# Two-layer sequence model: decay scan, convolutions, feed-forward, then Fourier mixing

A Trainium2 kernel in Tile, and a series of changes to it. Each change is traced through the code, then its result is given.

`layer0` walks each batch through generator stages: `project` and `scan` form the decayed state, `attend_and_convolve` adds its output to the input and convolves across features, `convolve_time` applies three causal taps, and feed-forward stages write `x4`; `layer1` then transforms, mixes and inverts in the frequency domain. Inside `attend_and_convolve`, `attend(i)` makes `x1` and `z` for one of 32 pairs of 128-row chunks, `convolve` sums matmuls over a pair and its neighbours in `cv`, and `add_up` gathers column sums in `st`. TensorE fills PSUM tiles of one or two banks, ScalarE runs the Gelu, Square and affine steps, VectorE most of the elementwise work, and the DMA queues of SP, ACT and GpSimd move tiles to and from DRAM. The stages of `layer0` share slots of the pools `fr`, `bk` and `rowp` and single-slot PSUM pools. The framework derives every semaphore from traced accesses and frees a slot when all traced accessors of its tile are done.

## The inputs

The reference program's inputs, by name, type and shape:

~~~text
x: float32 [4, 512, 128, 64]
L0_conv_ln_attn_g: float32 [8192]
L0_conv_ln_attn_b: float32 [8192]
L0_conv_ln_freq_g: float32 [8192]
L0_conv_ln_freq_b: float32 [8192]
L0_conv_ln_time_g: float32 [8192]
L0_conv_ln_time_b: float32 [8192]
L0_conv_Wk: float32 [8192, 64]
L0_conv_Wv: float32 [8192, 64]
L0_conv_Wr: float32 [8192, 64]
L0_conv_Wo: float32 [64, 8192]
L0_conv_w_decay: float32 [64]
L0_conv_freq_W: float32 [64, 64, 3]
L0_conv_freq_b: float32 [64]
L0_conv_time_W: float32 [8192, 1, 3]
L0_conv_time_b: float32 [8192]
L0_conv_time_ln_g: float32 [8192]
L0_conv_time_ln_b: float32 [8192]
L0_conv_ffn_W1: float32 [64, 256]
L0_conv_ffn_b1: float32 [256]
L0_conv_ffn_W2: float32 [256, 64]
L0_conv_ffn_b2: float32 [64]
L1_conv_w_real: float32 [64, 128, 128]
L1_conv_w_imag: float32 [64, 128, 128]
~~~

## The kernel

This version passes the check below. Parts that the changes do not touch are left out, as marked.

~~~python
from contextlib import ExitStack
import numpy as np
import concourse.bass as bass
import concourse.tile as tile
from concourse import mybir
from concourse.masks import make_identity
from concourse._compat import with_exitstack
F32 = mybir.dt.float32
AF = mybir.ActivationFunctionType
ALU = mybir.AluOpType
PSUM = bass.MemoryType.PSUM
DRAM = bass.MemoryType.DRAM
P = 128
T = 512
NF = 128
H = 64
D = NF * H
NCH = D // P
SL = 512
NS = D // SL
NPR = NCH // 2
NT = T // P
S = 64
FF = 4 * H
M = 128
KMA = 25
HALO = KMA // 2
TURN = 16
MODES = np.concatenate([np.arange(0, M, 4), np.arange(2, M, 4), np.arange(1, M, 2)])
IMAG = np.roll(MODES, H)
HALVES = np.arange(D).reshape(-1, 2, 2, 2, H)
HALVES[:, 1] = HALVES[:, 1, :, ::-1].copy()
HALVES = HALVES.reshape(D)
EPS = 1e-5
G1, B1, G2, B2, G3, B3, TB, G4, B4, W0, W1, W2 = range(12)
@with_exitstack
def conv_seq_kernel(
    ctx: ExitStack,
    tc: tile.TileContext,
    x: bass.AP,
    xt: bass.AP,
    vecs: bass.AP,
    wkvr: bass.AP,
# ... lines 44 to 60 left out
):
    B = x.shape[0]
    dram = ctx.enter_context(tc.tile_pool(name="dram", bufs=1, space=DRAM))
    x4 = [dram.tile([T, D], F32, tag=f"x4_{b}", name=f"x4_{b}") for b in range(B)]
    layer0(tc, dram, x, xt, vecs, wkvr, wo, wdec, wconv, fbias, w1, fb1, w2, fb2, x4)
    layer1(tc, x4, wri, dftv, dftd, dfte, idfte, idfto, avg, avgh, out)
@with_exitstack
def layer0(ctx, tc, dram, x, xt, vecs, wkvr, wo, wdec, wconv, fbias, w1, fb1, w2, fb2, x4):
    nc = tc.nc
    B = x.shape[0]
    x2d = [dram.tile([NCH, P, T], F32, tag=f"x2_{b}", name=f"x2_{b}") for b in range(B)]
    tod = [dram.tile([NCH, P, T], F32, tag=f"to_{b}", name=f"to_{b}") for b in range(B)]
    cgd = dram.tile([NCH, 2, P], F32, tag="cgd", name="cgd")
    decay = ctx.enter_context(tc.tile_pool(name="decay", bufs=1))
    fr = ctx.enter_context(tc.tile_pool(name="fr", bufs=3))
    const = ctx.enter_context(tc.tile_pool(name="const", bufs=1))
    bk = ctx.enter_context(tc.tile_pool(name="bk", bufs=2))
    rowp = ctx.enter_context(tc.tile_pool(name="rowp", bufs=1))
    tiny = ctx.enter_context(tc.tile_pool(name="tiny", bufs=2))
    ps_a = ctx.enter_context(tc.tile_pool(name="ps_a", bufs=1, space=PSUM))
    ps_c = ctx.enter_context(tc.tile_pool(name="ps_c", bufs=1, space=PSUM))
    ps_s = ctx.enter_context(tc.tile_pool(name="ps_s", bufs=1, space=PSUM))
    ps_m = ctx.enter_context(tc.tile_pool(name="ps_m", bufs=1, space=PSUM))
    ps_p = ctx.enter_context(tc.tile_pool(name="ps_p", bufs=1, space=PSUM))
    def two(pool, tag):
        return pool.tile([P, 2, SL], F32, tag=tag, name=tag)
    ident = const.tile([P, P], F32, name="ident")
    make_identity(nc, ident)
    mhalf = const.tile([P, NT], F32, name="mhalf")
    nc.gpsimd.memset(mhalf, -0.5)
    ones = const.tile([P, 32], F32, name="ones")
    nc.gpsimd.memset(ones, 1.0)
    pick = const.tile([P, 2], F32, name="pick")
    nc.gpsimd.memset(pick, 0.0)
    for q in range(4):
        nc.gpsimd.memset(pick[32 * q : 32 * q + 1, q % 2 : q % 2 + 1], 1.0 / D)
    onesd = const.tile([P, 1], F32, name="onesd")
    nc.gpsimd.memset(onesd, 1.0 / D)
    def load(name, src):
        t = const.tile(list(src.shape), F32, name=name)
        nc.scalar.dma_start(t, src)
        return t
# ... lines 103 to 109 left out
    fb2_sb = load("fb2_sb", fb2)
    sel = const.tile([P, 2, 2, S], F32, name="sel")
    for k in range(2):
        for i in range(2):
            nc.vector.tensor_copy(sel[:, k, i, :], ident[:, k * S : (k + 1) * S])
    nc.scalar.activation(dec, dec, AF.Exp)
    nc.scalar.activation(dec, dec, AF.Exp, scale=-1.0)
    decb = decay.tile([P, T], F32, name="decb")
    nc.vector.tensor_copy(decb, dec.to_broadcast([P, T]))
    cgr = const.tile([P, NPR, H], F32, name="cgr")
    at_one = const.tile([P, 2], F32, name="at_one")
    nc.vector.tensor_reduce(at_one[:, 0:1], ident.rearrange("p (q k) -> p q k", k=32)[:, :, 1], mybir.AxisListType.X, ALU.add)
    nc.vector.tensor_scalar(at_one[:, 1:2], at_one[:, 0:1], -1.0, 1.0, ALU.mult, ALU.add)
    tb_all = vec[:, TB, :]
    fix = vec[:, G3 : B3 + 1, :].rearrange("p k c -> p c k")
    AHEAD = 14
    halves = [slice(0, H), slice(H, P)]
    def neighbours(q, c):
        return (c - 1, q), (c + 1, 1 - q)
    def rows_of(q, d):
        return 1 - q if d < 0 else q
    def prepare():
        both = rowp.tile([P, SL], F32, tag="rg", name="both")[:, 0:P].rearrange("p (k c) -> p k c", k=2)
        pcs = two(ps_c, "c"), two(ps_m, "m")
        for k, v in ((0, G2), (1, B2)):
            for r in range(2):
                for q in range(2):
                    j = r if q == 0 else 1 - r
                    o, src = pcs[r][:, k, 0:NCH], vec[:, v, :]
                    at = slice(2 * q + j, NCH, 4)
                    nc.tensor.matmul(
                        o[:, at], lhsT=wc_sb[:, q, 0:P], rhs=src[:, at], start=q == 0, stop=True,
                        skip_group_check=True,
                    )
                for q in range(2):
                    j = r if q == 0 else 1 - r
                    for d, n in neighbours(q, 0):
                        first, last = 2 * q + j, 2 * q + j + NCH - 4
                        first, last = first + 4 * (first + d < 0), last - 4 * (last + d >= NCH)
                        qn = (first + d) // 2 % 2
                        rs = halves[rows_of(qn, d)]
                        nc.tensor.matmul(
                            pcs[r][halves[n], k, first : last + 1 : 4], lhsT=wc_sb[rs, qn, P:],
                            rhs=vec[rs, v, first + d : last + d + 1 : 4], start=False, stop=True,
                            skip_group_check=True,
                        )
        for r in range(2):
            for q in range(2):
                at = slice(2 * q + (r if q == 0 else 1 - r), NCH, 4)
                nc.vector.tensor_scalar_mul(both[:, 0, at], pcs[r][:, 0, at], -1.0)
                nc.vector.tensor_scalar(both[:, 1, at], pcs[r][:, 1, at], fb_sb, None, ALU.add)
        pg = two(ps_c, "c")
        nc.tensor.transpose(pg[:, 0, 0:P], both.rearrange("p k c -> p (k c)"), ident)
        cgt = rowp.tile([P, SL], F32, tag="state", name="cgt")[:, 0:P]
        nc.vector.tensor_copy(cgt, pg[:, 0, 0:P])
        for k in range(2):
            nc.scalar.dma_start(cgd[:, k, :], cgt[k * NCH : (k + 1) * NCH, :])
        cg4 = cgd.rearrange("(i j) k (h m) -> h j k i m", j=2, h=2)
        for h in range(2):
            for j in range(2):
                q = 32 * (2 * h + j)
                nc.scalar.dma_start(cgr[q : q + 2, :, :], cg4[h, j])
        t012 = rowp.tile([P, SL], F32, tag="rg", name="t012")[:, 0 : 3 * NCH].rearrange("p (k c) -> p k c", k=3)
        t0, t1, t2 = t012[:, 0, :], t012[:, 1, :], t012[:, 2, :]
        nc.vector.tensor_tensor(t0, vec[:, W0, :], vec[:, B3, :], ALU.mult)
        nc.vector.tensor_tensor(t1, vec[:, W1, :], vec[:, B3, :], ALU.mult)
        nc.vector.tensor_tensor(t1, t1, t0, ALU.add)
        nc.vector.tensor_tensor(t2, vec[:, W2, :], vec[:, B3, :], ALU.mult)
        nc.vector.tensor_tensor(t2, t2, t1, ALU.add)
        nc.vector.tensor_tensor(tb_all, vec[:, TB, :], t2, ALU.add)
        for k in (W0, W1, W2):
            nc.vector.tensor_tensor(vec[:, k, :], vec[:, k, :], vec[:, G3, :], ALU.mult)
        nc.vector.tensor_scalar_mul(fix[:, :, 0], t1, -1.0)
        nc.vector.tensor_scalar_mul(fix[:, :, 1], t0, -1.0)
    sums = {}
    def rsqrt(rs, var):
        nc.gpsimd.tensor_scalar(rs, var, EPS, None, ALU.add)
        nc.gpsimd.tensor_tensor(rs, rs, mhalf, ALU.pow)
    def cols(name):
        return tiny.tile([P, NT], F32, tag=name, name=name)
    def spread(ps, col):
        for t in range(NT):
            nc.tensor.matmul(
                ps[:, t * P : (t + 1) * P], lhsT=col[:, t : t + 1].to_broadcast([P, P]), rhs=ident,
                start=True, stop=True,
            )
    def add_up(st, i, pair, squares, first, last):
        for j in range(2):
            for k, src in ((0, pair), (1, squares)):
                q = 2 * j + k
                nc.tensor.matmul(
                    st[32 * q : 32 * q + 32, :], lhsT=ones, rhs=src[:, j, :],
                    start=first, stop=last,
                )
    def finish(st, bank, tag):
        s_sb = rowp.tile([P, SL], F32, tag="s", name="s_sb")
        nc.scalar.copy(s_sb, st)
        yield CHAIN
        pm = bank()
        for t in range(NT):
            nc.tensor.matmul(
                pm[:, 2 * t : 2 * t + 2], lhsT=s_sb[:, t * P : (t + 1) * P], rhs=pick,
                start=True, stop=True,
            )
        me = tiny.tile([P, NT, 2], F32, tag=f"me{tag}", name="me")
        nc.vector.tensor_copy(me.rearrange("p t k -> p (t k)"), pm[:, 0 : 2 * NT])
        return me[:, :, 0], me[:, :, 1]
    def moments(mean, square, tag):
        var, rs, mrs = cols(f"var{tag}"), cols(f"rs{tag}"), cols(f"mrs{tag}")
        nc.vector.tensor_tensor(var, mean, mean, ALU.mult)
        nc.vector.tensor_tensor(var, square, var, ALU.subtract)
        rsqrt(rs, var)
        nc.vector.tensor_tensor(mrs, mean, rs, ALU.mult)
        return rs, mrs
    def rows(bank, a, b, names):
        both = rowp.tile([P, 2, SL], F32, tag=names, name=names)
        for k, col in enumerate((a, b)):
            pb = bank()
            spread(pb, col)
            nc.scalar.copy(both[:, k, :], pb)
            yield CHAIN
        return both[:, 0, :], both[:, 1, :]
    def pair_of(row):
        return row.unsqueeze(1).to_broadcast([P, 2, SL])
    def load_x(b, i):
        xp = fr.tile([P, 2, SL], F32, tag="xp", name="xp")
        nc.sync.dma_start(xp, xt[b, 2 * i : 2 * i + 2].rearrange("c p t -> p c t"))
        return xp
    def spare(tag, n):
        return fr.tile([P, 2, n], F32, tag=tag, name=tag, bufs={"z": 4, "wx": 2}.get(tag, 3))
    def c_bank():
        return two(ps_c, "c")
    def of_a():
        return two(ps_a, "a")[:, 0, :]
    def of_p():
        return ps_p.tile([P, SL], F32, tag="p", name="p")
# ... lines 246 to 253 left out
    free_s = [True]
    feeding = [False]
    held = [False]
    narrowly = set()
    unscanned = [True]
    def project(b):
        pa = two(ps_m, "m") if b == 1 else two(ps_a, "a")
        held[0] = b == 1
        if b == 0:
            psum_w = ps_p.tile([P, SL], F32, tag="p", name="psum_w")
        stt = rowp.tile([P, NT, NS, 6], F32, tag="stt", name="stt")
        def token_major(i, xk):
            s, h = i // 2, i % 2 * 2
            nc.sync.dma_start(
                xk, x[b, h * P : (h + 2) * P, s * SL : (s + 1) * SL].rearrange("(t p) d -> p t d", p=P)
            )
            return xk
        def statistics(i, xk):
            s, h = i // 2, i % 2 * 2
            for t in range(2):
                stats = nc.vector.bn_stats(stt[:, h + t, s, :], xk[:, t, :])
                if b > 1:
                    tc.keep_in_program_order(stats)
        def weights(i):
            if i < NPR:
                w = spare("wx", 4 * S + SL).rearrange("p k n -> p (k n)")[:, 0 : 16 * S]
                w = w.rearrange("p (c s) -> p c s", c=4)
                nc.sync.dma_start(w, wkvr[2 * i : 2 * i + 4, :, 0 : 4 * S].rearrange("c p s -> p c s"))
                for k in range(2):
                    ws[i + k] = w[:, 2 * k : 2 * k + 2, :]
        def scale_weights(i, wq, pinned=False):
            for j in range(2):
                w = wq[:, j, 0 : 3 * S]
                scaled = nc.vector.tensor_scalar_mul(w, w, vec[:, G1, 2 * i + j : 2 * i + j + 1])
                if pinned:
                    tc.keep_in_program_order(scaled)
        ws, xps, xks = {}, {}, {}
        if b > 1:
            weights(0)
            scale_weights(0, ws[0])
            xps[0] = load_x(b, 0)
        for i in range(NPR):
            first, last = i == 0, i == NPR - 1
            if b > 1:
                xks[i] = token_major(i, two(bk, "sq" if i % 2 else "x2"))
                if i % 2 == 0:
                    weights(i + 2)
                if not last:
                    xps[i + 1] = load_x(b, i + 1)
                wq, xp = ws.pop(i), xps.pop(i)
                for k in (i - 2, NPR - 2, NPR - 1) if last else (i - 2,):
                    if k in xks:
                        statistics(k, xks.pop(k))
            else:
                if unscanned[0]:
                    wq, xk = two(fr, "x1")[:, :, 0 : 4 * S + 3], spare("z", SL)
                else:
                    both = spare("wx", 4 * S + SL)
                    wq, xk = both[:, :, 0 : 4 * S], both[:, :, 4 * S :]
                n = 4 * S + 2 * (b == 0)
                nc.sync.dma_start(wq[:, :, 0 : n], wkvr[2 * i : 2 * i + 2, :, 0 : n].rearrange("c p s -> p c s"))
                xp = load_x(b, i)
                statistics(i, token_major(i, xk))
            if b == 0:
                nc.gpsimd.memset(wq[:, :, n:], 1.0)
                for j in range(2):
                    c = 2 * i + j
                    w = wq[:, j, :]
                    nc.tensor.matmul(
                        psum_w[0 : S + 2, 0 : 4 * S + 3], lhsT=w[:, 3 * S : 4 * S + 2], rhs=w,
                        start=c == 0, stop=c == NCH - 1,
                    )
            if b < 2:
                scale_weights(i, wq)
            elif not last:
                scale_weights(i + 1, ws[i + 1], True)
            for j in range(2):
                for k in range(2):
                    nc.tensor.matmul(
                        pa[:, k, :], lhsT=wq[:, j, k * P : (k + 1) * P], rhs=xp[:, j, :],
                        start=first and j == 0, stop=last and j == 1,
                    )
                yield 1.0
        kvrg = rowp.tile([P, 2, SL], F32, tag="kvrg", name="kvrg")
        nc.scalar.copy(kvrg, pa)
        held[0] = False
        projected[b] = (kvrg, stt, psum_w) if b == 0 else (kvrg, stt)
    def scan(b):
        kvrg, stt, *left = projected.pop(b)
        bank = of_p if b == 1 else of_a
        rs, sq = cols("rs1"), cols("sq1")
        mean = cols("mean1")
        var = cols("var1")
        mv = tiny.tile([P, NT, 2], F32, tag="mv", name="mv")
        for t in range(NT):
            nc.vector.bn_aggr(mv[:, t, :], stt[:, t, :, :])
        nc.vector.tensor_copy(mean, mv[:, :, 0])
        nc.vector.tensor_tensor(sq, mean, mean, ALU.mult)
        nc.vector.tensor_tensor(sq, sq, mv[:, :, 1], ALU.add)
        nc.vector.tensor_copy(var, mv[:, :, 1])
        rsqrt(rs, var)
        if b == 0:
            psum_w, = left
            w_sb = rowp.tile([P, SL], F32, tag="rg", name="w_sb")
            nc.vector.tensor_copy(w_sb[0 : S + 2, 0 : 4 * S + 3], psum_w[0 : S + 2, 0 : 4 * S + 3])
            twice = rowp.tile([P, SL], F32, tag="state", name="twice")
# ... lines 360 to 373 left out
            gw = sums["gw"] = const.tile([P, 3], F32, name="gw")
            bw = sums["bw"] = const.tile([P, 3], F32, name="bw")
# ... lines 376 to 378 left out
            qo = sums["qo"] = const.tile([P, S + 1], F32, name="qo")
            nc.vector.tensor_copy(qo[S:P, 0:S], pq[S:P, 0:S])
            nc.vector.tensor_scalar_mul(qo[S:P, S:], pq[S:P, S + 2 :], 1.0 / D)
        gw, bw, qo = sums["gw"], sums["bw"], sums["qo"]
        rb, mb = yield from rows(bank, rs, mean, "rm" if b > 1 else "rm3")
        if b == 0:
            kv = two(fr, "x1")
        else:
            kv = spare("wx", 4 * S + SL)[:, :, 0:SL]
        for k in range(2):
            pk = bank()
# ... lines 390 to 392 left out
            )
            nc.vector.scalar_tensor_tensor(kv[:, k, :], mb, gw[:, k : k + 1], pk, ALU.mult, ALU.add)
            nc.vector.tensor_tensor(kv[:, k, :], kv[:, k, :], rb, ALU.mult)
            yield CHAIN
        pr = bank()
        nc.tensor.matmul(
# ... lines 399 to 401 left out
        rg = rowp.tile([P, SL], F32, tag="rg", name="rg")
        nc.vector.scalar_tensor_tensor(rg, mb, gw[:, 2:3], pr, ALU.mult, ALU.add)
        nc.vector.tensor_tensor(rg, rg, rb, ALU.mult)
        nc.scalar.activation(rg, rg, AF.Sigmoid, bias=bw[:, 2:3])
        nc.vector.tensor_scalar(kv[:, 1, :], kv[:, 1, :], bw[:, 1:2], None, ALU.add)
        nc.vector.scalar_tensor_tensor(kv[:, 0, :], kv[:, 0, :], bw[:, 0:1], kv[:, 1, :], ALU.add, ALU.mult)
        state = rowp.tile([P, SL], F32, tag="state", name="state")
        nc.vector.tensor_tensor_scan(state, decb, kv[:, 0, :], 0.0, ALU.mult, ALU.add)
        rst = rowp.tile([P, SL], F32, tag="rst", name="rst", bufs=2)
        nc.vector.tensor_tensor(rst, rg, state, ALU.mult)
        yield CHAIN
        pq = bank()
        nc.tensor.matmul(pq[S:P, :], lhsT=qo[S:P, 0:S], rhs=rst[S:P, :], start=True, stop=True)
        hs = rowp.tile([P, SL], F32, tag="rg", name="hs")
        nc.vector.scalar_tensor_tensor(hs[S:P, :], kvrg[S:P, 1, :], 2.0, pq[S:P, :], ALU.mult, ALU.add)
        nc.vector.tensor_tensor(hs[S:P, :], hs[S:P, :], rst[S:P, :], ALU.mult)
        yield CHAIN
        pe = bank()
        for t in range(NT):
            tt = slice(t * P, (t + 1) * P)
            nc.tensor.matmul(pe[:, t : t + 1], lhsT=rst[S:P, tt], rhs=qo[S:P, S:], start=True, stop=True)
            nc.tensor.matmul(pe[:, NT + t : NT + t + 1], lhsT=hs[S:P, tt], rhs=onesd[S:P, :], start=True, stop=True)
        mean2 = cols("mean2")
        nc.vector.tensor_tensor(mean2, pe[:, 0:NT], mean, ALU.add)
        nc.vector.tensor_tensor(sq, pe[:, NT : 2 * NT], sq, ALU.add)
        rs, mrs = moments(mean2, sq, 2)
        scanned[b] = rst, rs, mrs
        unscanned[0] = False
        yield CHAIN
    def attend_and_convolve(b):
        rst, rs, mrs = scanned.pop(b)
        rb, mb = yield from rows(of_a, rs, mrs, "rm4" if b == 1 else "rm")
        nc.vector.tensor_scalar(mb, mb, at_one[:, 1:2], at_one[:, 0:1], ALU.mult, ALU.add)
        x1s, zs, ws, waiting = {}, {}, {}, {}
        def attend(i):
            xp = load_x(b, i)
            wo_sb = fr.tile([P, P], F32, tag="wo", name="wo_sb")
            nc.sync.dma_start(wo_sb, wo[:, i, :])
            at = two(ps_a, "a")
            for j in range(2):
                js = slice(j * S, (j + 1) * S)
                nc.tensor.matmul(at[:, j, :], lhsT=wo_sb[js, :], rhs=rst[js, :], start=True, stop=True)
            x1 = x1s[i] = fr.tile([P, 2, SL], F32, tag="x1", name="x1")
            nc.vector.tensor_tensor(x1, at, xp, ALU.add)
            z = fr.tile([P, 2, SL], F32, tag="z", name="z", bufs=4)
            for j in range(2):
                zs[2 * i + j] = z[:, j, :]
            nc.vector.tensor_tensor(z, x1, pair_of(rb), ALU.mult)
        def scaled(i):
            wcs = fr.tile([P, 2, P + H], F32, tag="wcs", name="wcs")
            for j in range(2):
                c = 2 * i + j
                ws[c] = wcs[:, j, :]
                nc.scalar.mul(wcs[:, j, :], wc_sb[:, i % 2, :], vec[:, G2, c : c + 1])
        def convolve(i):
            cv = c_bank() if i % 2 or held[0] else two(ps_m, "m")
            for h in range(2):
                for j in range(2):
                    q = 32 * (2 * h + j)
                    nc.tensor.matmul(
                        cv[h * H : (h + 1) * H, j, :], lhsT=cgr[q : q + 2, i, :], rhs=mb[q : q + 2, :],
                        start=True, stop=False,
                    )
            for j in range(2):
                c = 2 * i + j
                for n, h in neighbours(i % 2, c):
                    if 0 <= n < NCH:
                        rs = halves[rows_of(n // 2 % 2, n - c)]
                        nc.tensor.matmul(
                            cv[halves[h], j, :], lhsT=ws[n][rs, P:], rhs=zs[n][rs, :], start=False, stop=False
                        )
            for j in range(2):
                c = 2 * i + j
                nc.tensor.matmul(cv[:, j, :], lhsT=ws[c][:, 0:P], rhs=zs[c], start=False, stop=True)
            nc.scalar.activation(cv, cv, AF.Gelu_apprx_tanh)
            x2 = two(bk, "x2")
            nc.vector.tensor_tensor(x2, cv, x1s.pop(i), ALU.add)
            nc.gpsimd.dma_start(x2d[b][2 * i : 2 * i + 2].rearrange("c p t -> p c t"), x2)
            sq2 = bk.tile([P, 2, SL], F32, tag="sq", name="sq2")
            nc.scalar.activation(sq2, x2, AF.Square)
            for c in (2 * i - 2, 2 * i - 1):
                zs.pop(c, None)
                ws.pop(c, None)
            if i + 2 < NPR:
                scaled(i + 2)
            waiting[i] = x2, sq2
        for i in range(NPR + 3):
            while begin[attend_and_convolve] < b + (min(i, 3) - 3) / 4:
                yield BLOCKED
            if i < 2:
                scaled(i)
            if i < NPR:
                attend(i)
                yield 1.0
            if 1 < i < NPR + 2:
                convolve(i - 2)
                yield 5.0
            while i == 3 and feeding[0]:
                yield BLOCKED
            if i == 3:
                st = ps_s.tile([P, SL], F32, tag="s", name="st")
                free_s[0] = False
            if i > 2:
                add_up(st, i - 3, *waiting.pop(i - 3), i == 3, i == NPR + 2)
                yield 1.0
            if b == 0 and i >= NPR and i < NPR + 2:
                begin[attend_and_convolve] = b + (0.25 if i == NPR else 0.75)
        begin[attend_and_convolve], free_s[0] = b + 1, True
        mean3, sq3 = yield from finish(st, of_a, 3)
        carried[b] = moments(mean3, sq3, 3)
    def fetch(tag, src, b, i):
        t = bk.tile([P, 2, SL], F32, tag=tag, name=tag, bufs=3 if tag == "kx" else 2)
        nc.sync.dma_start(t, src[b][2 * i : 2 * i + 2].rearrange("c p t -> p c t"))
        return t
    def normed(b, i, x2, xr, rb, mb, pinned=False):
        nc.sync.dma_start(x2, x2d[b][2 * i : 2 * i + 2].rearrange("c p t -> p c t"))
        first = nc.vector.tensor_tensor(xr, x2, pair_of(rb), ALU.mult)
        if pinned:
            tc.keep_in_program_order(first)
        nc.vector.tensor_tensor(xr, xr, pair_of(mb), ALU.subtract)
    def tapped(b, i, xr, to, pinned=False):
        for j in range(2):
            c = slice(2 * i + j, 2 * i + j + 1)
            nc.scalar.activation(
                to[:, j, :], xr[:, j, :], AF.Identity, bias=tb_all[:, c], scale=vec[:, W2, c]
            )
            for k, w in ((1, W1), (2, W0)):
                tap = nc.vector.scalar_tensor_tensor(
                    to[:, j, k:], xr[:, j, : SL - k], vec[:, w, c], to[:, j, k:], ALU.mult, ALU.add
                )
                if pinned and j == 0 and k == 1:
                    tc.keep_in_program_order(tap)
        cc = slice(2 * i, 2 * i + 2)
        nc.gpsimd.tensor_tensor(to[:, :, 0:2], to[:, :, 0:2], fix[:, cc, :], ALU.add)
        nc.gpsimd.dma_start(tod[b][cc].rearrange("c p t -> p c t"), to)
    def convolve_ahead(b, bank):
        rb, mb = yield from rows(bank, *carried[b], "rm3")
        ahead[b] = rb, mb
        for i in range(AHEAD):
            xr = spare("x1", SL)
            normed(b, i, xr, xr, rb, mb, True)
            yield
            tapped(b, i, xr, spare("z", SL), True)
            yield
    def convolve_time(b):
        bank = of_a if b == B - 1 else of_p
        made = AHEAD if b in ahead else 0
        moment = carried.pop(b)
        if made:
            rb, mb = ahead.pop(b)
        else:
            rb, mb = yield from rows(bank, *moment, "rm" if b == B - 1 else "rm3")
        st = bank()
        waiting, added = [], 0
        n = NPR - made
        for k in range(n + 2):
            while waiting and waiting[0][0] == k - 2:
                add_up(st, 0, *waiting.pop(0)[1:], added == 0, added == NPR - 1)
                added += 1
            if k < n:
                if b == B - 1:
                    x2, xr, to, sq = spare("xp", SL), spare("x1", SL), spare("z", SL), two(bk, "sq")
                else:
                    x2 = bk.tile([P, 2, SL], F32, tag="kx", name="x2", bufs=3)
                    xr, to = two(bk, "kd"), bk.tile([P, 2, SL], F32, tag="k3", name="to", bufs=3)
                    sq = bk.tile([P, 2, SL], F32, tag="sq4", name="sq4", bufs=2)
                normed(b, made + k, x2, xr, rb, mb, made > 0 and k < 4)
                tapped(b, made + k, xr, to)
                nc.scalar.activation(sq, to, AF.Square)
                waiting.append((k, to, sq))
                i = k * made // n
                if i != (k + 1) * made // n:
                    to = fetch("kh", tod, b, i)
                    sq = bk.tile([P, 2, SL], F32, tag="mid", name="sq5", bufs=4)
                    nc.scalar.activation(sq, to, AF.Square)
                    waiting.append((k, to, sq))
            yield 7.0 * (NPR + 2) / (n + 2)
        mean, sq = yield from finish(st, bank, 4)
        causal[b] = moments(mean, sq, 4)
    def residual(b, i):
        rb, mb = scale[b]
        x2 = fetch("kx", x2d, b, i)
        to = fetch("kh", tod, b, i)
        d = two(bk, "kd")
        nc.vector.tensor_tensor(d, to, pair_of(rb), ALU.mult)
        nc.vector.tensor_tensor(d, d, pair_of(mb), ALU.subtract)
        return x2, d
    def add_residual(b, i, x2, d):
        x3 = spare("z", SL) if b == B - 1 and i < 2 else bk.tile([P, 2, SL], F32, tag="k3", name="x3", bufs=3)
        for j in range(2):
            c = slice(2 * i + j, 2 * i + j + 1)
            tc.keep_in_program_order(nc.scalar.activation(
                d[:, j, :], d[:, j, :], AF.Identity, bias=vec[:, B4, c], scale=vec[:, G4, c]
            ))
        nc.vector.tensor_tensor(x3, d, x2, ALU.add)
        return x3
    def open_feed(b):
        last = b == B - 1
        scale[b] = yield from rows(of_a if last else of_p, *causal.pop(b), "rm3" if last else "rm4")
        opened[b] = {}
        for i in range(2):
            opened[b][i] = add_residual(b, i, *residual(b, i))
            yield CHAIN
    def feed_forward(b):
# ... lines 606 to 612 left out
        def unit():
            turn[0] ^= 1
            return two(ps_m, "m") if turn[0] else c_bank()
        def widen(i, q):
            x3 = x3s[i]
            pm = unit()
            for h in range(2):
                for j in range(2):
                    nc.tensor.matmul(
                        pm[halves[j], h, :], lhsT=w1_sb[halves[h], q * H : (q + 1) * H], rhs=x3[halves[h], j, :],
                        start=True, stop=True,
                    )
            mid = mids[i, q] = bk.tile([P, 2, SL], F32, tag="mid", name="mid", bufs=4)
            nc.scalar.activation(mid, pm, AF.Gelu_apprx_tanh, bias=fb1_sb[:, q : q + 1])
        def narrow(i, q):
            if q == 0:
                sums2[i] = of_p(), ps_s.tile([P, SL], F32, tag="s", name="pb")
# ... lines 630 to 642 left out
            else:
                x4s[i] = [bk.tile([P, SL], F32, tag="x4t", name="x4t", bufs=3) for _ in range(2)]
            for j, pa in enumerate(sums2.pop(i)):
                nc.vector.scalar_tensor_tensor(x4s[i][j], pa, fb2_sb, x3[:, j, :], ALU.add, ALU.add)
        def store(i):
# ... lines 648 to 652 left out
            if i % 2 == 0:
                obs[s] = bk.tile([P, NT, SL], F32, tag="ob", name="ob")
# ... lines 655 to 691 left out
    CHAIN = 6.0
    BLOCKED = -1.0
    def run(b, stages):
        for stage, share in stages:
            for weight in stage(b):
                if weight == CHAIN or stage is attend_and_convolve:
                    narrowly.add((stage, b))
                elif weight != BLOCKED:
                    narrowly.discard((stage, b))
                yield BLOCKED if weight == BLOCKED else weight * share / whole[stage]
            narrowly.discard((stage, b))
# ... lines 703 to 727 left out
    def nothing(b):
        yield 1.0
    J, Z, A, C, O, F = project, scan, attend_and_convolve, convolve_time, open_feed, feed_forward
# ... lines 731 to 752 left out
def layer1(ctx, tc, x4, wri, dftv, dftd, dfte, idfte, idfto, avg, avgh, out):
    nc = tc.nc
    B = len(x4)
    CG = 4
    G = 2
    dft = ctx.enter_context(tc.tile_pool(name="dft", bufs=1))
    io = ctx.enter_context(tc.tile_pool(name="io", bufs=2))
    const = ctx.enter_context(tc.tile_pool(name="const1", bufs=1))
    spec = ctx.enter_context(tc.tile_pool(name="spec", bufs=1))
    ps = ctx.enter_context(tc.tile_pool(name="ps", bufs=4, space=PSUM))
    def load(pool, eng, name, src):
        t = pool.tile(list(src.shape), F32, name=name)
        eng.dma_start(t, src)
        return t
# ... lines 767 to 773 left out
    def bank(tag):
        return ps.tile([P, SL], F32, tag=tag, name=tag)
    def by_c(row):
        return row.rearrange("p (a c l) -> p a l c", c=H, l=2)
    def by_n(row):
        return row.rearrange("p (a l c) -> p a l c", c=H, l=2)
    def evacuate(i, dst, src):
        if i % 2:
            nc.scalar.copy(dst, src)
        else:
            nc.vector.tensor_copy(dst, src)
    def slab(b, s):
        xin = io.tile([P, NT, SL], F32, tag="big", name="xin", bufs=5)
        nc.sync.dma_start(
            xin, x4[b][:, s * SL : (s + 1) * SL].rearrange("(c p) d -> p c d", p=P)
        )
        return xin
    def shifted_slab(b, s):
        xin = io.tile([P, NT, SL], F32, tag="big", name="xin", bufs=5)
        c = slice(s * SL, (s + 1) * SL)
        nc.sync.dma_start(xin[TURN:P, 0, :], x4[b][0 : P - TURN, c])
        nc.sync.dma_start(xin[0:TURN, 0, :], x4[b][T - TURN : T, c])
        nc.sync.dma_start(xin[:, 1:NT, :], x4[b][P - TURN : T - TURN, c].rearrange("(c p) d -> p c d", p=P))
        return xin
    def transform(b, xf):
        for g in range(NS // 2):
            edge = io.tile([P, SL], F32, tag="edge", name="edge")
            uv, ev, pf = [], [], []
            for k in range(2):
# ... lines 803 to 810 left out
                u = io.tile([P, 2, SL], F32, tag="uv0", name="u")
                v = io.tile([P, 2, SL], F32, tag="uv1", name="v")
                nc.vector.tensor_tensor(v, xin[:, 0:2, :], xin[:, 2:4, :], ALU.subtract)
                nc.vector.tensor_tensor(u, xin[:, 0:2, :], xin[:, 2:4, :], ALU.add)
                t = io.tile([P, 2, SL], F32, tag="ev", name="ev")
# ... lines 816 to 849 left out
    def mix(xf):
        xc = xf.rearrange("p b r (a c l) -> p b r a c l", c=H, l=2)
        for g in range(H // CG):
            w = io.tile([P, CG, 2, 2, M], F32, tag="big", name="w", bufs=5)
# ... lines 854 to 878 left out
    def invert(b, xf):
        halves = {}
        def waves(s):
# ... lines 882 to 888 left out
            even = io.tile([P, 2, SL], F32, tag="ev", name="even")
            two = io.tile([P, SL], F32, tag="even", name="two")
# ... lines 891 to 894 left out
            for i in range(2):
                pm = io.tile([P, 2, SL], F32, tag=f"uv{i}", name="pm")
# ... lines 897 to 899 left out
        def trends(s):
            c = slice(s * SL, (s + 1) * SL)
            xin = slab(b, s)
            halo = io.tile([P, SL], F32, tag="edge", name="halo")
# ... lines 904 to 925 left out
    with tc.manual_schedule(engines={nc.tensor.engine}):
        for b0 in range(0, B, G):
            xf = spec.tile([P, G, 2, D], F32, tag="xf", name="xf")
# ... lines 929 to 974 left out
    def cols(v):
        return v[HALVES].reshape(NCH, P).T
# ... lines 977 to 1013 left out
def kernel(**inputs):
# ... lines 1015 to 1020 left out
    args = [nc.dram_tensor(f"in_{n}", v.shape, F32, kind="ExternalInput").ap() for n, v in arrays.items()]
    args.append(nc.dram_tensor("out_0", (x.shape[0], T, D), F32, kind="ExternalOutput").ap())
# ... lines 1023 to 1027 left out
~~~

## The check

Each version is built for the chip and then run in the instruction-level simulator with its race detector on. The run must end, and the outputs must be finite and agree with the reference within bounds. A version can fail by a data race (a PSUM bank conflict among them), a semaphore race, a deadlock, NaN or inf, wrong values, a read of memory that it has not written, or a refusal by the build. The simulator fills memory that was never written with NaN and refuses most reads of bytes that still belong to an earlier tile. Tile gives a tile its slot at its first write; tiles of one tag take their slots in the order in which the code first writes them, while other ready work may be reordered; a deadlock over slots is found when the kernel is built.

## Change 1, to the kernel above

This one passes the check and is taken as given; some later changes start from it.

~~~diff
--- before.py
+++ after.py
@@ -116,7 +116,9 @@
     nc.scalar.activation(dec, dec, AF.Exp, scale=-1.0)
     decb = decay.tile([P, T], F32, name="decb")
     nc.vector.tensor_copy(decb, dec.to_broadcast([P, T]))
-    cgr = const.tile([P, NPR, H], F32, name="cgr")
+    cgs = [const.tile([P, P], F32, name=f"cg{k}") for k in range(3)]
+    for cg in cgs:
+        nc.gpsimd.memset(cg, 0.0)
     at_one = const.tile([P, 2], F32, name="at_one")
     nc.vector.tensor_reduce(at_one[:, 0:1], ident.rearrange("p (q k) -> p q k", k=32)[:, :, 1], mybir.AxisListType.X, ALU.add)
     nc.vector.tensor_scalar(at_one[:, 1:2], at_one[:, 0:1], -1.0, 1.0, ALU.mult, ALU.add)
@@ -164,11 +166,6 @@
         nc.vector.tensor_copy(cgt, pg[:, 0, 0:P])
         for k in range(2):
             nc.scalar.dma_start(cgd[:, k, :], cgt[k * NCH : (k + 1) * NCH, :])
-        cg4 = cgd.rearrange("(i j) k (h m) -> h j k i m", j=2, h=2)
-        for h in range(2):
-            for j in range(2):
-                q = 32 * (2 * h + j)
-                nc.scalar.dma_start(cgr[q : q + 2, :, :], cg4[h, j])
         t012 = rowp.tile([P, SL], F32, tag="rg", name="t012")[:, 0 : 3 * NCH].rearrange("p (k c) -> p k c", k=3)
         t0, t1, t2 = t012[:, 0, :], t012[:, 1, :], t012[:, 2, :]
         nc.vector.tensor_tensor(t0, vec[:, W0, :], vec[:, B3, :], ALU.mult)
@@ -313,7 +310,7 @@
                 n = 4 * S + 2 * (b == 0)
                 nc.sync.dma_start(wq[:, :, 0 : n], wkvr[2 * i : 2 * i + 2, :, 0 : n].rearrange("c p s -> p c s"))
                 xp = load_x(b, i)
-                statistics(i, token_major(i, xk))
+                token_major(i, xk)
             if b == 0:
                 nc.gpsimd.memset(wq[:, :, n:], 1.0)
                 for j in range(2):
@@ -325,6 +322,7 @@
                     )
             if b < 2:
                 scale_weights(i, wq)
+                statistics(i, xk)
             elif not last:
                 scale_weights(i + 1, ws[i + 1], True)
             for j in range(2):
@@ -432,7 +430,7 @@
         rst, rs, mrs = scanned.pop(b)
         rb, mb = yield from rows(of_a, rs, mrs, "rm4" if b == 1 else "rm")
         nc.vector.tensor_scalar(mb, mb, at_one[:, 1:2], at_one[:, 0:1], ALU.mult, ALU.add)
-        x1s, zs, ws, waiting = {}, {}, {}, {}
+        x1s, zs, ws, cvs, waiting = {}, {}, {}, {}, {}
         def attend(i):
             xp = load_x(b, i)
             wo_sb = fr.tile([P, P], F32, tag="wo", name="wo_sb")
@@ -448,19 +446,21 @@
                 zs[2 * i + j] = z[:, j, :]
             nc.vector.tensor_tensor(z, x1, pair_of(rb), ALU.mult)
         def scaled(i):
+            for j in range(2):
+                at = H * (j ^ i % 2)
+                nc.sync.dma_start(cgs[i % 3][at : at + 2, :], cgd[2 * i + j])
             wcs = fr.tile([P, 2, P + H], F32, tag="wcs", name="wcs")
             for j in range(2):
                 c = 2 * i + j
                 ws[c] = wcs[:, j, :]
                 nc.scalar.mul(wcs[:, j, :], wc_sb[:, i % 2, :], vec[:, G2, c : c + 1])
-        def convolve(i):
-            cv = c_bank() if i % 2 or held[0] else two(ps_m, "m")
-            for h in range(2):
-                for j in range(2):
-                    q = 32 * (2 * h + j)
+        def around(i):
+            cv = cvs[i] = c_bank() if i % 2 or held[0] else two(ps_m, "m")
+            for j in range(2):
+                rs = halves[j ^ i % 2]
+                for hs in halves:
                     nc.tensor.matmul(
-                        cv[h * H : (h + 1) * H, j, :], lhsT=cgr[q : q + 2, i, :], rhs=mb[q : q + 2, :],
-                        start=True, stop=False,
+                        cv[hs, j, :], lhsT=cgs[i % 3][rs, hs], rhs=mb[rs, :], start=True, stop=False
                     )
             for j in range(2):
                 c = 2 * i + j
@@ -470,14 +470,19 @@
                         nc.tensor.matmul(
                             cv[halves[h], j, :], lhsT=ws[n][rs, P:], rhs=zs[n][rs, :], start=False, stop=False
                         )
+        def convolve(i):
+            cv = cvs.pop(i)
             for j in range(2):
                 c = 2 * i + j
                 nc.tensor.matmul(cv[:, j, :], lhsT=ws[c][:, 0:P], rhs=zs[c], start=False, stop=True)
             nc.scalar.activation(cv, cv, AF.Gelu_apprx_tanh)
-            x2 = two(bk, "x2")
+            if b and i % 3 == 2:
+                both = bk.tile([P, NT, SL], F32, tag="ob", name="both")
+                x2, sq2 = both[:, 0:2, :], both[:, 2:4, :]
+            else:
+                x2, sq2 = two(bk, "x2"), two(bk, "sq")
             nc.vector.tensor_tensor(x2, cv, x1s.pop(i), ALU.add)
             nc.gpsimd.dma_start(x2d[b][2 * i : 2 * i + 2].rearrange("c p t -> p c t"), x2)
-            sq2 = bk.tile([P, 2, SL], F32, tag="sq", name="sq2")
             nc.scalar.activation(sq2, x2, AF.Square)
             for c in (2 * i - 2, 2 * i - 1):
                 zs.pop(c, None)
@@ -485,25 +490,29 @@
             if i + 2 < NPR:
                 scaled(i + 2)
             waiting[i] = x2, sq2
-        for i in range(NPR + 3):
+        late = 4 if b else 3
+        for i in range(NPR + late):
             while begin[attend_and_convolve] < b + (min(i, 3) - 3) / 4:
                 yield BLOCKED
-            if i < 2:
-                scaled(i)
-            if i < NPR:
-                attend(i)
-                yield 1.0
-            if 1 < i < NPR + 2:
-                convolve(i - 2)
-                yield 5.0
             while i == 3 and feeding[0]:
                 yield BLOCKED
             if i == 3:
                 st = ps_s.tile([P, SL], F32, tag="s", name="st")
                 free_s[0] = False
-            if i > 2:
-                add_up(st, i - 3, *waiting.pop(i - 3), i == 3, i == NPR + 2)
-                yield 1.0
+            if i < 2:
+                scaled(i)
+            if i < NPR:
+                attend(i)
+            if 1 < i < NPR + 2:
+                around(i - 2)
+            if b and i > 3:
+                yield 7.0
+            if i >= late:
+                add_up(st, i - late, *waiting.pop(i - late), i == late, i == NPR + late - 1)
+            if 1 < i < NPR + 2:
+                convolve(i - 2)
+            if not b or i <= 3:
+                yield 7.0
             if b == 0 and i >= NPR and i < NPR + 2:
                 begin[attend_and_convolve] = b + (0.25 if i == NPR else 0.75)
         begin[attend_and_convolve], free_s[0] = b + 1, True
~~~

## Change 2, on top of change 1

~~~diff
--- before.py
+++ after.py
@@ -310,7 +310,7 @@
                 n = 4 * S + 2 * (b == 0)
                 nc.sync.dma_start(wq[:, :, 0 : n], wkvr[2 * i : 2 * i + 2, :, 0 : n].rearrange("c p s -> p c s"))
                 xp = load_x(b, i)
-                token_major(i, xk)
+                statistics(i, token_major(i, xk))
             if b == 0:
                 nc.gpsimd.memset(wq[:, :, n:], 1.0)
                 for j in range(2):
@@ -322,7 +322,6 @@
                     )
             if b < 2:
                 scale_weights(i, wq)
-                statistics(i, xk)
             elif not last:
                 scale_weights(i + 1, ws[i + 1], True)
             for j in range(2):
@@ -437,8 +436,10 @@
             nc.sync.dma_start(wo_sb, wo[:, i, :])
             at = two(ps_a, "a")
             for j in range(2):
-                js = slice(j * S, (j + 1) * S)
-                nc.tensor.matmul(at[:, j, :], lhsT=wo_sb[js, :], rhs=rst[js, :], start=True, stop=True)
+                for hs in halves:
+                    nc.tensor.matmul(
+                        at[hs, j, :], lhsT=wo_sb[halves[j], hs], rhs=rst[halves[j], :], start=True, stop=True
+                    )
             x1 = x1s[i] = fr.tile([P, 2, SL], F32, tag="x1", name="x1")
             nc.vector.tensor_tensor(x1, at, xp, ALU.add)
             z = fr.tile([P, 2, SL], F32, tag="z", name="z", bufs=4)
@@ -447,8 +448,7 @@
             nc.vector.tensor_tensor(z, x1, pair_of(rb), ALU.mult)
         def scaled(i):
             for j in range(2):
-                at = H * (j ^ i % 2)
-                nc.sync.dma_start(cgs[i % 3][at : at + 2, :], cgd[2 * i + j])
+                nc.sync.dma_start(cgs[i % 3][j * H : j * H + 2, :], cgd[2 * i + j])
             wcs = fr.tile([P, 2, P + H], F32, tag="wcs", name="wcs")
             for j in range(2):
                 c = 2 * i + j
@@ -457,10 +457,10 @@
         def around(i):
             cv = cvs[i] = c_bank() if i % 2 or held[0] else two(ps_m, "m")
             for j in range(2):
-                rs = halves[j ^ i % 2]
                 for hs in halves:
                     nc.tensor.matmul(
-                        cv[hs, j, :], lhsT=cgs[i % 3][rs, hs], rhs=mb[rs, :], start=True, stop=False
+                        cv[hs, j, :], lhsT=cgs[i % 3][halves[j], hs], rhs=mb[halves[j], :],
+                        start=True, stop=False,
                     )
             for j in range(2):
                 c = 2 * i + j
@@ -476,13 +476,10 @@
                 c = 2 * i + j
                 nc.tensor.matmul(cv[:, j, :], lhsT=ws[c][:, 0:P], rhs=zs[c], start=False, stop=True)
             nc.scalar.activation(cv, cv, AF.Gelu_apprx_tanh)
-            if b and i % 3 == 2:
-                both = bk.tile([P, NT, SL], F32, tag="ob", name="both")
-                x2, sq2 = both[:, 0:2, :], both[:, 2:4, :]
-            else:
-                x2, sq2 = two(bk, "x2"), two(bk, "sq")
+            x2 = two(bk, "x2")
             nc.vector.tensor_tensor(x2, cv, x1s.pop(i), ALU.add)
             nc.gpsimd.dma_start(x2d[b][2 * i : 2 * i + 2].rearrange("c p t -> p c t"), x2)
+            sq2 = bk.tile([P, 2, SL], F32, tag="sq", name="sq2")
             nc.scalar.activation(sq2, x2, AF.Square)
             for c in (2 * i - 2, 2 * i - 1):
                 zs.pop(c, None)
@@ -490,8 +487,7 @@
             if i + 2 < NPR:
                 scaled(i + 2)
             waiting[i] = x2, sq2
-        late = 4 if b else 3
-        for i in range(NPR + late):
+        for i in range(NPR + 3):
             while begin[attend_and_convolve] < b + (min(i, 3) - 3) / 4:
                 yield BLOCKED
             while i == 3 and feeding[0]:
@@ -506,13 +502,12 @@
             if 1 < i < NPR + 2:
                 around(i - 2)
             if b and i > 3:
-                yield 7.0
-            if i >= late:
-                add_up(st, i - late, *waiting.pop(i - late), i == late, i == NPR + late - 1)
+                yield 3.0
+            if i > 2:
+                add_up(st, i - 3, *waiting.pop(i - 3), i == 3, i == NPR + 2)
             if 1 < i < NPR + 2:
                 convolve(i - 2)
-            if not b or i <= 3:
-                yield 7.0
+            yield 4.0 if b and i > 3 else 7.0
             if b == 0 and i >= NPR and i < NPR + 2:
                 begin[attend_and_convolve] = b + (0.25 if i == NPR else 0.75)
         begin[attend_and_convolve], free_s[0] = b + 1, True
~~~

The change keys the cgs rows to j alone, splits attend's matmuls by output half, drops the ob tiles, restores the earlier statistics order and gives every batch the same add_up delay. Two things are to be checked: whether around's matmuls on halves[j] and the neighbour matmuls on rs accumulate correctly in cv, and whether two slots each of x2 and sq serve convolve and project without a cycle.

`around` now starts bank `j` from rows `halves[j]`, and `scaled` loads `cgs` at `j * H`, so each product still has the right value. Each of these matmuls is 64 rows by 64 columns, and so is each neighbour matmul on `rs = halves[rows_of(n // 2 % 2, n - c)]`. For pair 0, `j` = 0, both use rows 0-63.

Pair 1 lies in `c_bank()`, since `i % 2` is 1. For `j` = 0, c = 2, the neighbour n = 1 goes to `halves[1]`; `rows_of(0, -1)` is 1, so it reads rows 64-127. The preceding write to that half of bank 0 is `around`'s own, from rows 0-63. Only the two `j` = 1 matmuls, on the other bank, stand between, and no wait does. The Trainium skill's page "PSUM — Partial Sum Buffer" says different row tiles may not write one bank and quadrant at once, and that software must order them.

`x2` and `sq` hold: pair i-4 was summed one iteration before `convolve(i - 2)` writes. The version fails by the unordered writes to `cv`.

Verdict: it fails with a data race.

Result: the version failed with a data race.

~~~text
PsumBankConflict: PSUM bank conflict (core 0): PE WRITE(c_1138) and the earlier PE WRITE(c_1138) both use PSUM bank 2, partitions 64-95, and nothing orders them: the earlier instruction is PE instruction #330 and engine PE is only synchronized with PE instructions through #320. PSUM collision: two Tensor Engine matmuls from different row tiles (stationary operands at SBUF partitions 0 and 64, tiling mode 64x64) write the same PSUM bank quadrant (partitions 64-127 and 64-127) without ordering. The PE array runs different row tiles of one tiling mode concurrently; on trn2 this is NRT error 1004 (PSUM_COLLISION) at 4 or more fp32 columns per matmul and silently wrong sums at 1-2 columns. Order the two with a semaphore wait, or put them on different banks. (neuron-cc's scheduler fences such pairs, in a pass concourse does not run; Tile serializes the accesses to each PSUM bank.)
[cut]
~~~

## Change 3, on top of change 1

~~~diff
--- before.py
+++ after.py
@@ -310,7 +310,7 @@
                 n = 4 * S + 2 * (b == 0)
                 nc.sync.dma_start(wq[:, :, 0 : n], wkvr[2 * i : 2 * i + 2, :, 0 : n].rearrange("c p s -> p c s"))
                 xp = load_x(b, i)
-                token_major(i, xk)
+                statistics(i, token_major(i, xk))
             if b == 0:
                 nc.gpsimd.memset(wq[:, :, n:], 1.0)
                 for j in range(2):
@@ -322,7 +322,6 @@
                     )
             if b < 2:
                 scale_weights(i, wq)
-                statistics(i, xk)
             elif not last:
                 scale_weights(i + 1, ws[i + 1], True)
             for j in range(2):
@@ -437,8 +436,10 @@
             nc.sync.dma_start(wo_sb, wo[:, i, :])
             at = two(ps_a, "a")
             for j in range(2):
-                js = slice(j * S, (j + 1) * S)
-                nc.tensor.matmul(at[:, j, :], lhsT=wo_sb[js, :], rhs=rst[js, :], start=True, stop=True)
+                for hs in halves:
+                    nc.tensor.matmul(
+                        at[hs, j, :], lhsT=wo_sb[halves[j], hs], rhs=rst[halves[j], :], start=True, stop=True
+                    )
             x1 = x1s[i] = fr.tile([P, 2, SL], F32, tag="x1", name="x1")
             nc.vector.tensor_tensor(x1, at, xp, ALU.add)
             z = fr.tile([P, 2, SL], F32, tag="z", name="z", bufs=4)
~~~

The change calls statistics directly after token_major again and splits each attend matmul into two that each write half of at's partitions. Two things are to be checked: whether the four matmuls in attend cover both banks of at with the right wo_sb columns and rst rows, and whether the xk slots are released in time with bn_stats traced ahead of scale_weights.

`halves` is `[0:64]` and `[64:128]`, equal to the old `js` slices because `S` and `H` are both 64. For each `j`, the two matmuls take rows `halves[j]` of `wo_sb`, its columns `hs`, and `rst[halves[j], :]`, and write partitions `hs` of bank `j`. Together the four cover 128 partitions of both banks once. None accumulates, and the two on one bank write different 32-partition quadrants, so neither `start=True` touches the other's result. Bank `j` is fed from the one row tile `halves[j]`, so no two row tiles meet in a bank. The `x1` add reads `at` before the single slot of tag `a` passes on.

`xk` lies in a `z` tile with four slots, or in columns 256-767 of a `wx` tile with two. Its readers are the two `bn_stats`, which read only what its DMA loaded and write `stt`. The other users of a `wx` tile, `scale_weights` and the four `pa` matmuls, are traced in the same iteration. Nothing that frees tile i waits for tile i+2, so moving `bn_stats` ahead of `scale_weights` adds no circle.

Verdict: it passes the check.

Result: the version passed the check.

## Change 4, on top of change 3

~~~diff
--- before.py
+++ after.py
@@ -477,13 +477,10 @@
                 c = 2 * i + j
                 nc.tensor.matmul(cv[:, j, :], lhsT=ws[c][:, 0:P], rhs=zs[c], start=False, stop=True)
             nc.scalar.activation(cv, cv, AF.Gelu_apprx_tanh)
-            if b and i % 3 == 2:
-                both = bk.tile([P, NT, SL], F32, tag="ob", name="both")
-                x2, sq2 = both[:, 0:2, :], both[:, 2:4, :]
-            else:
-                x2, sq2 = two(bk, "x2"), two(bk, "sq")
+            x2 = two(bk, "x2")
             nc.vector.tensor_tensor(x2, cv, x1s.pop(i), ALU.add)
             nc.gpsimd.dma_start(x2d[b][2 * i : 2 * i + 2].rearrange("c p t -> p c t"), x2)
+            sq2 = bk.tile([P, 2, SL], F32, tag="sq", name="sq2")
             nc.scalar.activation(sq2, x2, AF.Square)
             for c in (2 * i - 2, 2 * i - 1):
                 zs.pop(c, None)
@@ -491,8 +488,7 @@
             if i + 2 < NPR:
                 scaled(i + 2)
             waiting[i] = x2, sq2
-        late = 4 if b else 3
-        for i in range(NPR + late):
+        for i in range(NPR + 3):
             while begin[attend_and_convolve] < b + (min(i, 3) - 3) / 4:
                 yield BLOCKED
             while i == 3 and feeding[0]:
@@ -508,8 +504,8 @@
                 around(i - 2)
             if b and i > 3:
                 yield 7.0
-            if i >= late:
-                add_up(st, i - late, *waiting.pop(i - late), i == late, i == NPR + late - 1)
+            if i > 2:
+                add_up(st, i - 3, *waiting.pop(i - 3), i == 3, i == NPR + 2)
             if 1 < i < NPR + 2:
                 convolve(i - 2)
             if not b or i <= 3:
~~~

The change takes x2 and sq2 from their bk tags for every pair and runs add_up three iterations behind for all batches, keeping the single yield of later batches. Two things are to be checked: whether add_up opens and closes its sum in st on the first and last pairs, and whether x2 and sq slots shared with project are released without waiting on work queued behind them.

`range(NPR + 3)` runs i from 0 to 34. `st` is made at i = 3, ahead of `add_up` in that iteration, and `add_up` runs for i = 3 to 34 on pairs 0 to 31. Pair 0 entered `waiting` at i = 2 and pair 31 at i = 33, each one iteration before its pop. The flag `i == 3` opens the sums on pair 0 and `i == NPR + 2`, which is 34, closes them on pair 31. The four matmuls of one call write four different quadrants of the bank, so their starts clear only their own sums. `finish` reads `st` after the loop, when every group is closed.

When `convolve(i - 2)` writes `x2`, the second slot back belongs to pair i-4, whose `add_up` was traced in iteration i-1. Pair i-3 has been passed to `add_up` earlier in iteration i. All readers of the older tiles thus come before the write, and `sq2` follows the same count. The yield lies between `around` and `add_up` and moves none of them behind the write. A tile of `project` in these tags ends with its `statistics`, which reads only data its own DMA loaded.

Verdict: it passes the check.

Result: the version passed the check.

## Change 5, to the kernel above

~~~diff
--- before.py
+++ after.py
@@ -433,16 +433,23 @@
         rb, mb = yield from rows(of_a, rs, mrs, "rm4" if b == 1 else "rm")
         nc.vector.tensor_scalar(mb, mb, at_one[:, 1:2], at_one[:, 0:1], ALU.mult, ALU.add)
         x1s, zs, ws, waiting = {}, {}, {}, {}
+        by_dma = b == 1
+        late = 3 if by_dma else 2
         def attend(i):
-            xp = load_x(b, i)
+            if not by_dma:
+                xp = load_x(b, i)
             wo_sb = fr.tile([P, P], F32, tag="wo", name="wo_sb")
             nc.sync.dma_start(wo_sb, wo[:, i, :])
             at = two(ps_a, "a")
             for j in range(2):
                 js = slice(j * S, (j + 1) * S)
                 nc.tensor.matmul(at[:, j, :], lhsT=wo_sb[js, :], rhs=rst[js, :], start=True, stop=True)
-            x1 = x1s[i] = fr.tile([P, 2, SL], F32, tag="x1", name="x1")
-            nc.vector.tensor_tensor(x1, at, xp, ALU.add)
+            x1 = x1s[i] = spare("xp" if by_dma and i % 2 else "x1", SL)
+            if by_dma:
+                nc.scalar.copy(x1, at)
+                nc.gpsimd.dma_start(x1, xt[b, 2 * i : 2 * i + 2].rearrange("c p t -> p c t"), accum_op=ALU.add)
+            else:
+                nc.vector.tensor_tensor(x1, at, xp, ALU.add)
             z = fr.tile([P, 2, SL], F32, tag="z", name="z", bufs=4)
             for j in range(2):
                 zs[2 * i + j] = z[:, j, :]
@@ -485,7 +492,7 @@
             if i + 2 < NPR:
                 scaled(i + 2)
             waiting[i] = x2, sq2
-        for i in range(NPR + 3):
+        for i in range(NPR + late + 1):
             while begin[attend_and_convolve] < b + (min(i, 3) - 3) / 4:
                 yield BLOCKED
             if i < 2:
@@ -501,8 +508,8 @@
             if i == 3:
                 st = ps_s.tile([P, SL], F32, tag="s", name="st")
                 free_s[0] = False
-            if i > 2:
-                add_up(st, i - 3, *waiting.pop(i - 3), i == 3, i == NPR + 2)
+            if i > late:
+                add_up(st, i - late - 1, *waiting.pop(i - late - 1), i == late + 1, i == NPR + late)
                 yield 1.0
             if b == 0 and i >= NPR and i < NPR + 2:
                 begin[attend_and_convolve] = b + (0.25 if i == NPR else 0.75)
~~~

The change makes batch 1 copy at into x1 and add the input by an accumulating DMA, alternates x1 between two tags, and runs that batch's add_up one iteration later. Two things are to be checked: whether z and x2 read x1 only after the accumulation has landed, and whether the xp, x1, x2 and sq slots can be released in the order in which their tiles are first written.

For b = 1, `nc.scalar.copy(x1, at)` writes `x1`, the GpSimd DMA with `accum_op=ALU.add` reads and rewrites it, and the `z` product and the `x2` add are traced after. The framework makes the DMA wait for the copy and both VectorE reads wait for the DMA's completion count. The Trainium skill's page "DMA: Bandwidth & Descriptors" states that the full increment means all data landed, and that accumulation belongs to the GpSimd queue, which is used here. No other access of that tile stands between.

Even pairs take tag `x1`, odd pairs `xp`, three slots each; this batch's `attend` calls no `load_x`. A pair lives from iteration i to `convolve` in i+2, so at most two live pairs share a tag. In `x2` and `sq`, `convolve(i - 2)` is traced while pairs i-4 and i-3 hold both slots, and `add_up` of pair i-4 follows. The convolution's matmuls write `cv`, and that `add_up` reads only `ones` and pair i-4's tiles, so it runs while the new `x2` add waits, and then frees the slot. The loop to i = 35 sums pair 31 with `stop`.

Verdict: it passes the check.

Result: the version passed the check.
